# A change to a kernel

A Trainium2 kernel in raw Bass. Each change is traced through the code before it is run; then its result is given, and at the end why.

## The inputs

The reference program's inputs, by name, type and shape:

~~~text
x: float32 [128, 32, 128]
ctx_1024: float32 [128, 257, 128]
mask_BxS2_bk0: bool [128, 257]
mask_Bx1x1xS2_if1: int32 [128, 1, 1, 257]
L0_xattn_g1: float32 [128]
L0_xattn_b1: float32 [128]
L0_xattn_g2: float32 [128]
L0_xattn_b2: float32 [128]
L0_xattn_Wq: float32 [128, 1024]
L0_xattn_Wkv: float32 [128, 2048]
L0_xattn_Wout: float32 [1024, 128]
L0_attn_W_in: float32 [128, 128]
L0_attn_b_in: float32 [128]
L0_attn_W_gate: float32 [128, 128]
L0_attn_b_gate: float32 [128]
L0_attn_forget_lambda: float32 [128]
L0_ffn_w_gate: float32 [384, 128]
L0_ffn_w_up: float32 [384, 128]
L0_ffn_w_down: float32 [128, 384]
L1_xattn_W_q: float32 [128, 128]
L1_xattn_b_q: float32 [128]
L1_xattn_W_k: float32 [128, 128]
L1_xattn_b_k: float32 [128]
L1_xattn_W_v: float32 [128, 128]
L1_xattn_b_v: float32 [128]
L1_xattn_W_o: float32 [128, 128]
L1_xattn_b_o: float32 [128]
L1_attn_W_qkv: float32 [128, 384]
L1_attn_b_qkv: float32 [384]
L1_attn_W_proj: float32 [128, 128]
L1_attn_b_proj: float32 [128]
L1_ffn_gate_w: float32 [16, 128]
L1_ffn_w_gate_up: float32 [16, 128, 128]
L1_ffn_w_down: float32 [16, 64, 128]
L1_ffn_shared_w_gate: float32 [352, 128]
L1_ffn_shared_w_up: float32 [352, 128]
L1_ffn_shared_w_down: float32 [128, 352]
L1_ffn_shared_gate_w: float32 [1, 128]
~~~

## The kernel

This version passes the check below. Parts that the changes do not touch are left out, as marked.

~~~python
from contextlib import ExitStack
import numpy as np
import concourse.bass as bass
from concourse import mybir
F32 = mybir.dt.float32
BF16 = mybir.dt.bfloat16
F32R = mybir.dt.float32r
U8 = mybir.dt.uint8
I32 = mybir.dt.int32
ALU = mybir.AluOpType
ACT = mybir.ActivationFunctionType
AX = mybir.AxisListType
ds = bass.ds
P = 128
B, L, D = 128, 32, 128
N_CTX = 257
TOK = B * L
TILES = TOK // P
BPT = P // L
CH = 512
CHUNKS = TOK // CH
# ... lines 22 to 24 left out
GROUPS = 4
# ... lines 26 to 32 left out
NEG0 = 3e38
# ... lines 34 to 49 left out
def ln_stats(k, stack, name, extra=None):
# ... lines 51 to 54 left out
    mean, rstd, twice = tile("mean"), tile("rstd"), tile("twice")
# ... lines 56 to 95 left out
        def _(act):
            for n, root in enumerate((rstd,) if extra is None else (rstd, twice)):
                act.wait_ge(inv_ready, n + 1)
                nc.scalar.activation(root[:], inv[:], ACT.Sqrt).then_inc(root_ready, 1)
    return (mean, rstd) if extra is None else (mean, rstd, twice)
def layer_norm_T(k, name, yT):
    nc = k.nc
    with ExitStack() as stack:
        mean, rstd = ln_stats(k, stack, name)
        z = stack.enter_context(nc.sbuf_tensor(f"{name}_z", [P, 2, 4, D], F32))
        bank = [stack.enter_context(nc.psum_tensor(f"{name}_ps{u}", [P, CH], F32)) for u in range(2)]
        z_ready, turned, copied = k.sem(f"{name}_z_ready"), k.sem(f"{name}_turned"), k.sem(f"{name}_copied")
        with nc.Block() as block:
            @block.vector
            def _(dve):
                with dve.Fori(0, CHUNKS // 4) as g:
                    for i in range(4):
                        c, u = g * 4 + i, i % 2
                        dve.wait_ge(turned, c + 1)
                        for j in range(4):
                            t = c * 4 + j
                            last = nc.vector.tensor_scalar(z[:, u, j, :], k.x[:, ds(t * D, D)], mean[:, ds(t, 1)],
                                                           rstd[:, ds(t, 1)], ALU.subtract, ALU.mult)
                        last.then_inc(z_ready, 1)
            @block.tensor
            def _(pe):
                pe.sem_inc(turned, 2)
                with pe.Fori(0, CHUNKS // 4) as g:
                    for i in range(4):
                        c, u = g * 4 + i, i % 2
                        pe.wait_ge(z_ready, c + 1)
                        pe.wait_ge(copied, c + 1)
                        for j in range(4):
                            last = nc.tensor.transpose(bank[u][:, j * P:(j + 1) * P], z[:, u, j, :], k.ident[:])
                        last.then_inc(turned, 1)
            @block.scalar
            def _(act):
                act.sem_inc(copied, 2)
                with act.Fori(0, CHUNKS // 4) as g:
                    for i in range(4):
                        c, u = g * 4 + i, i % 2
                        act.wait_ge(turned, c + 3)
                        nc.scalar.activation(yT[:, ds(c * CH, CH)], bank[u][:], ACT.Copy).then_inc(copied, 1)
                act.wait_ge(copied, CHUNKS + 2)
def key_order(cols, kt):
    return cols.rearrange("p (j t c) -> p t c j", j=KEY_STEP, t=2)[:, kt]
def setup(k, io):
    nc = k.nc
    keep = k.keep
    sb = lambda name, shape, dt=F32: keep.enter_context(nc.sbuf_tensor(name, shape, dt))
    k.x = sb("x", [P, TILES * D])
    k.stats = sb("stats", [P, TILES + 1, 6])
    k.ident = sb("ident", [P, P])
# ... lines 149 to 151 left out
    k.zero = sb("zero", [P, 1])
# ... lines 153 to 161 left out
    k.bo, k.bproj = sb("bo", [P, D]), sb("bproj", [P, D])
    k.w_in, k.w_gate = sb("w_inT", [P, P]), sb("w_gateT", [P, P])
    k.wq1, k.wk1, k.wv1, k.wo1 = (sb(n, [P, P]) for n in ("wq1T", "wk1T", "wv1T", "wo1T"))
# ... lines 165 to 170 left out
    (k.b_in, k.b_gate, k.lam, k.bq1, k.bk1, k.bv1, k.bq2, k.bk2, k.bv2, k.g2c, k.b2c, k.shg) = (
        k.cols[:, j:j + 1] for j in range(ROWS))
    k.xattn0_weights = ExitStack()
    k.A, k.U = (k.xattn0_weights.enter_context(nc.sbuf_tensor(n, [P, H, P], F32)) for n in ("A", "U"))
    with ExitStack() as stack:
# ... lines 176 to 192 left out
        turned, copied = k.sem("weights_turned"), k.sem("weights_copied")
# ... lines 194 to 260 left out
            def _(sp):
                sp.dma_start(k.x[:].rearrange("p (t d) -> p t d", d=D),
                             io["x"].rearrange("(t b) l d -> (b l) t d", b=BPT)).then_inc(x_loaded, 16)
                for dst, src in first[1::2]:
                    sp.dma_start(dst, src).then_inc(first_loaded, 16)
                for dst, src in by_sync:
                    sp.dma_start(dst, src).then_inc(loaded, 16)
                sp.wait_ge(mask_ready, 2)
                sp.dma_start(k.keep0, m0b[:]).then_inc(mask_stored, 16)
                sp.dma_start(k.keep1, m1b[:]).then_inc(mask_stored, 16)
                sp.wait_ge(mask_stored, 32)
# ... lines 272 to 323 left out
            def _(act):
                for dst, src in first[0::2]:
                    act.dma_start(dst, src).then_inc(first_loaded, 16)
                for n in range(len(groups)):
                    act.wait_ge(turned, n + 1)
                    nc.scalar.activation(*filled(n), ACT.Copy).then_inc(copied, 1)
                act.wait_ge(copied, len(groups))
# ... lines 331 to 352 left out
def wait(eng, sem, count):
    if not isinstance(count, int) or count > 0:
        eng.wait_ge(sem, count)
# ... lines 356 to 358 left out
def run_steps(eng, step, lead, lag=0, rest=8):
    for s in range(-lead, 8):
        step(s // 8, s % 8)
    with eng.Fori(1, (B - rest) // 8) as g:
        for j in range(8):
            step(g, j)
    for s in range(B - rest, B + lag):
        step(s // 8, s % 8)
def live(g, j, ahead, n=B):
    return not isinstance(g, int) or 0 <= 8 * g + j + ahead < n
def xattn0_inputs(k, io, stack):
    nc = k.nc
    k.latT = stack.enter_context(nc.sbuf_tensor("latT", [P, TOK], F32))
    k.tailT = stack.enter_context(nc.sbuf_tensor("tailT", [P, B], F32))
    with ExitStack() as st:
        z2 = st.enter_context(nc.sbuf_tensor("lat_z2", [P, 2, 4, D], F32))
        lat = st.enter_context(nc.sbuf_tensor("lat_affine", [P, 2, 4, D], F32))
        tail = st.enter_context(nc.sbuf_tensor("ctx_tail_affine", [P, 2, D], F32))
        bank = [st.enter_context(nc.psum_tensor(f"lat_ps{u}", [P, CH], F32)) for u in range(2)]
        tail_ps = st.enter_context(nc.psum_tensor("lat_ps_tail", [P, P], F32))
        z2_ready, z2_act, turned, copied = k.sem("lat_z2_ready"), k.sem("lat_z2_act"), k.sem("lat_turned"), k.sem("lat_copied")
        offset, offset_ready = st.enter_context(nc.sbuf_tensor("lat_offset", [P, TILES], F32)), k.sem("lat_offset_ready")
        scaled, affine_ready, stored = k.sem("lat_scaled"), k.sem("lat_affine_ready"), [k.sem(f"lat_stored{u}") for u in range(2)]
        tail_z, tail_scaled, tail_turned, tail_stored = (k.sem(f"ctx_tail_{n}") for n in ("z", "scaled", "turned", "stored"))
        spread = lambda a: a[:].unsqueeze(1).broadcast_to([P, 4, D])
        k.latents_stored = [(tail_stored, 16)] + [(sem, 16 * CHUNKS // 2 + 16) for sem in stored]
        mean, rstd, twice = ln_stats(k, st, "lat_ln", k.ctx_tail[:])
# ... lines 386 to 408 left out
            def _(pool):
                pool.wait_ge(tail_z, 1)
                nc.gpsimd.tensor_tensor(tail[:, 0, :], tail[:, 0, :], k.g1[:], ALU.mult).then_inc(tail_scaled, 1)
                pool.wait_ge(tail_scaled, 1)
                nc.gpsimd.tensor_tensor(tail[:, 1, :], tail[:, 0, :], k.b1[:], ALU.add).then_inc(tail_scaled, 1)
                with pool.Fori(0, CHUNKS // 2) as g:
                    c = g * 2
                    for u in range(2):
                        pool.wait_ge(scaled, c + (u + 1))
                        nc.gpsimd.tensor_tensor(lat[:, u], lat[:, u], spread(k.b2), ALU.add).then_inc(affine_ready, 1)
# ... lines 419 to 458 left out
            def _(sp):
                for u in range(2):
                    sp.sem_inc(stored[u], 16)
                with sp.Fori(0, CHUNKS // 2) as g:
                    c = g * 2
                    for u in range(2):
                        sp.wait_ge(affine_ready, c + (u + 1))
                        sp.dma_start(k.lat_dram[ds((c + u) * CH, CH), :].rearrange("(t p) d -> p t d", p=P),
                                     lat[:, u]).then_inc(stored[u], 16)
                sp.wait_ge(tail_scaled, 2)
                sp.dma_start(k.ctx_tail_dram, tail[:, 1, :]).then_inc(tail_stored, 16)
def xattn0(k, io):
    nc = k.nc
    with ExitStack() as stack:
        xattn0_inputs(k, io, stack)
        sb = lambda name, shape, dt=F32: stack.enter_context(nc.sbuf_tensor(name, shape, dt))
        psum = lambda name: stack.enter_context(nc.psum_tensor(name, [P, CH], F32))
        sem = k.sem
        raw = sb("a_raw", [P, 4, 2, D])
        stats, mv = sb("a_stats", [P, 2, 2, 6]), sb("a_mv", [P, 2, 2, 2])
        var, rstd = sb("a_var", [P, 2, 2]), sb("a_rstd", [P, 2, 2])
        z = sb("a_z", [P, 2, 2, D])
        xn = sb("a_xn", [P, 8, 2, D])
        tail = sb("a_tail", [P, 8, D])
        xnT = sb("a_xnT", [P, 2, 8, even(KEYS0)], F32R)
        kept = sb("a_kept", [P, 2, BPT, N_CTX], BF16)
        bias = sb("a_bias", [P, 8, KEYS0])
# ... lines 486 to 493 left out
        score_ps = [psum(f"a_score{grp}") for grp in range(GROUPS)]
        out_ps = stack.enter_context(nc.psum_tensor("a_out", [P, 2, CH], F32))
        ctx_ps, q_ps = psum("a_ctx"), psum("a_q")
# ... lines 497 to 499 left out
        tail_loaded = [sem(f"a_tail_loaded{u}") for u in range(2)]
        stats_ready, mv_ready, var_ready, rstd_ready = sem("a_stats_ready"), sem("a_mv_ready"), sem("a_var_ready"), sem("a_rstd_ready")
        z_ready, scaled, xn_ready = sem("a_z_ready"), sem("a_scaled"), sem("a_xn_ready")
        ctx_turned, xnT_hi, xnT_ready, keys_hi, keys_ready = (sem(f"a_{n}") for n in ("ctx_turned", "xnT_hi", "xnT_ready", "tile_keys_hi", "tile_keys_ready"))
# ... lines 504 to 510 left out
        LEAD, LAG = 7, 1
# ... lines 512 to 520 left out
        with nc.Block() as block:
            @block.sync
            def _(sp):
                def load_raw(g, j):
                    sp.dma_start(raw[:, j % 4], io["ctx_1024"][ds(g * 8 + j, 1), 0:2 * P, :].rearrange(
                        "b (p t) d -> p (b t) d", t=2)).then_inc(raw_loaded[j % 4], 16)
# ... lines 527 to 562 left out
            def _(pool):
# ... lines 564 to 570 left out
                def step(g, j):
# ... lines 572 to 584 left out
                    if b == 2 and live(g, j, 6):
                        slots = slice(4 * u, 4 * u + 4)
# ... lines 587 to 775 left out
def rglru0(k, io):
    nc = k.nc
    with ExitStack() as stack:
        sb = lambda name, shape: stack.enter_context(nc.sbuf_tensor(name, shape, F32))
        psum = lambda name: stack.enter_context(nc.psum_tensor(name, [P, CH], F32))
        sem = k.sem
        yT = sb("r_yT", [P, TOK])
        mean, rstd = ln_stats(k, stack, "r_ln")
        z = stack.enter_context(nc.sbuf_tensor("r_ln_z", [P, 2, 4, D], F32))
        ln_ps = [psum("r_ln0"), psum("r_ln1")]
        z_ready, ln_turned, ln_copied = sem("r_ln_z_ready"), sem("r_ln_turned"), sem("r_ln_copied")
# ... lines 787 to 865 left out
            def _(pool):
                nc.gpsimd.memset(one[:], 1.0).then_inc(one_ready, 1)
                pool.sem_inc(rooted, 2)
                with pool.Fori(0, CHUNKS // 2) as g:
                    c = g * 2
                    for u in range(2):
                        a = alpha[:, ds((c + u) * CH, CH)]
                        pool.wait_ge(rooted, c + (u + 1))
                        nc.gpsimd.tensor_tensor(square[:, u], a, a, ALU.mult).then_inc(squared, 1)
                        pool.wait_ge(scanned, c + (u + 1))
                        nc.gpsimd.tensor_tensor(drive[:, u], gate_in[:, ds((c + u) * CH, CH)], yT[:, ds((c + u) * CH, CH)], ALU.mult)\
                            .then_inc(drive_ready, 1)
            @block.scalar
            def _(act):
                act.wait_ge(one_ready, 1)
                with act.Fori(0, CHUNKS // 2) as g:
                    c = g * 2
                    for u in range(2):
                        act.wait_ge(squared, c + (u + 1))
                        act.wait_ge(scanned, c + (u + 1))
                        nc.scalar.activation(beta[:, u], square[:, u], ACT.Identity, bias=one[:], scale=-1.0).then_inc(beta_ready, 1)
                        act.wait_ge(beta_ready, c + (u + 1))
                        nc.scalar.activation(beta[:, u], beta[:, u], ACT.Sqrt, bias=k.tiny[:]).then_inc(rooted, 1)
# ... lines 889 to 924 left out
            def _(pe):
                pe.sem_inc(turned, 2)
                with pe.Fori(0, CHUNKS // 2) as g:
                    c = g * 2
                    for u in range(2):
                        pe.wait_ge(scanned, c + (u + 3))
                        pe.wait_ge(added, c + 1)
                        for j in range(4):
                            last = nc.tensor.transpose(hT_ps[u][:, j * P:(j + 1) * P], h[:, u, j * P:(j + 1) * P], k.ident[:])
                        last.then_inc(turned, 1)
def tensor_scale(k, name, stack, maxima, factor=None):
# ... lines 936 to 964 left out
            def _(pe):
                pe.wait_ge(chain, 2)
                for t in range(n):
                    last = nc.tensor.transpose(rows_ps[:, t * P:(t + 1) * P], rows[:, t, :], k.ident[:])
                last.then_inc(turned, 1)
    return [(q[:, 2, t:t + 1], q[:, 3, t:t + 1]) for t in range(n)]
def ffn0(k, io):
    nc = k.nc
    with ExitStack() as stack:
        sb = lambda name, shape: stack.enter_context(nc.sbuf_tensor(name, shape, F32))
        sem = k.sem
        yT = sb("f_yT", [P, TOK])
# ... lines 977 to 984 left out
        with ExitStack() as st:
# ... lines 986 to 991 left out
            copied = {"up": sem("f_up_copied"), "gate": sem("f_gate_copied")}
# ... lines 993 to 1049 left out
                def _(pool):
                    with pool.Fori(0, CHUNKS) as c:
                        cols = ds(c * CH, CH)
                        wait_apart(k, pool, y_hi, c + 1)
                        nc.gpsimd.tensor_tensor(y[:, LO, cols], yT[:, cols], y[:, HI, cols], ALU.subtract).then_inc(y_lo, 1)
                @block.tensor
                def _(pe):
                    pe.wait_ge(w_lo, 2)
                    with pe.Fori(0, CHUNKS) as c:
                        pe.wait_ge(y_lo, c + 1)
                        for n, t, ps, w in sides:
                            for j in range(FB0):
                                pe.wait_ge(copied[n], c * FB0 + (j + 1))
                                for p, (a, b) in enumerate(PASSES):
                                    last = nc.tensor.matmul(ps[j][:], w[:, a, j * P:(j + 1) * P], y[:, b, ds(c * CH, CH)],
                                                            start=(p == 0), stop=(p == len(PASSES) - 1))
                                last.then_inc(done[n], 1)
# ... lines 1067 to 1076 left out
                def step(n, u):
                    static = isinstance(n, int)
                    if not static or n + 2 < ITEMS:
                        nc.scalar.activation(item(all_gate, n + 2), item(all_gate, n + 2), ACT.Identity, bias=k.rne[:], scale=gate_inv)\
                            .then_inc(g_scaled, 1)
                    if not static or n >= 0:
                        if not static or n >= 3:
                            act.wait_ge(gs_ready, n - 2)
                        wait_apart(k, act, g_ready, n + 1)
                        nc.scalar.activation(part[:, u, :], item(all_gate, n), ACT.Sigmoid, scale=gate_step).then_inc(sig_ready, 1)
# ... lines 1087 to 1094 left out
            def _(pool):
                with pool.Fori(0, ITEMS) as n:
                    wait_apart(k, pool, g_scaled, n + 1)
                    nc.gpsimd.tensor_tensor(item(all_gate, n), item(all_gate, n), k.minus_rne[:].broadcast_to([P, W]), ALU.add)\
                        .then_inc(g_ready, 1)
# ... lines 1100 to 1128 left out
        with nc.Block() as block:
            @block.scalar
            def _(act):
                with act.Fori(0, ITEMS // 2) as g:
                    for u in range(2):
                        n = g * 2 + u
                        nc.scalar.activation(item(all_up, n), item(all_up, n), ACT.Identity, bias=k.rne[:], scale=up_inv).then_inc(up_scaled, 1)
                        nc.scalar.activation(item(all_gate, n), item(all_gate, n), ACT.Identity, bias=k.rne[:], scale=gs_inv)\
                            .then_inc(gs_scaled, 1)
            @block.gpsimd
            def _(pool):
                with pool.Fori(0, ITEMS // 2) as g:
                    for u in range(2):
                        n = g * 2 + u
                        wait_apart(k, pool, up_scaled, n + 1)
                        nc.gpsimd.tensor_tensor(item(all_up, n), item(all_up, n), k.minus_rne[:].broadcast_to([P, W]), ALU.add)\
                            .then_inc(up_ready, 1)
# ... lines 1146 to 1167 left out
        down_ps, turn_ps = ([stack.enter_context(nc.psum_tensor(f"f_{n}{u}", [P, CH], F32)) for u in range(2)] for n in ("down", "turn"))
        x_stats_ready, o_scaled, o_quantised, down_done, down_copied, turned, added = (
            sem(f"f_{n}") for n in ("x_stats_ready", "o_scaled", "o_quantised", "down_done", "down_copied", "turned", "added"))
        with nc.Block() as block:
            @block.scalar
            def _(act):
                def scale_o(c):
                    o = up[:, :, ds(c * CH, CH)]
                    nc.scalar.activation(o, o, ACT.Identity, bias=k.rne[:], scale=o_inv).then_inc(o_scaled, 1)
                def two_chunks(c, more):
                    for u in range(2):
# ... lines 1179 to 1182 left out
                        nc.scalar.activation(part[:, u, 0:CH], down_ps[u][:], ACT.Copy).then_inc(down_copied, 1)
# ... lines 1184 to 1215 left out
            def _(pe):
# ... lines 1217 to 1223 left out
                with pe.Fori(0, CHUNKS // 2) as g:
# ... lines 1225 to 1227 left out
                    for u in range(2):
                        pe.wait_ge(down_copied, c + (u + 2))
                        pe.wait_ge(added, c + 1)
                        for j in range(4):
                            last = nc.tensor.transpose(turn_ps[u][:, j * P:(j + 1) * P], part[:, u, j * P:(j + 1) * P], k.ident[:])
                        last.then_inc(turned, 1)
def xattn1(k, io):
    nc = k.nc
    sem = k.sem
    with ExitStack() as stack:
# ... lines 1238 to 1319 stand in the diff
        kept = sb("b_kept", [P, 2, BPT, N_CTX], BF16)
        bias = sb("b_bias", [P, 8, N_CTX])
        v_rows = sb("b_v_rows", [P, 2, BPT, D])
        qbd = sb("b_qbd", [P, 2, BPT, HG, L])
        kT = sb("b_kT", [P, 8, N_CTX])
        v = sb("b_v", [P, 8, 2, D])
        neg = sb("b_neg", [P, 2, GROUPS, N_CTX])
        nmax = sb("b_nmax", [P, 2, GROUPS])
        prob = sb("b_prob", [P, 4, GROUPS, N_CTX])
        rsum, rinv = sb("b_rsum", [P, 8, GROUPS]), sb("b_rinv", [P, 8, GROUPS])
        blocks, probT = sb("b_blocks", [P, 2, KEY_STEP, 2, 2, GROUPS, L]), sb("b_probT", [P, 2, 4, 2, 2, GROUPS, L])
        last_part = sb("b_last_part", [P, 8, D])
        weight = sb("b_weight", [P, 2, D])
        own = sb("b_own", [P, 2, HG, BPT, L])
        psum = lambda name: stack.enter_context(nc.psum_tensor(name, [P, CH], F32))
# ... lines 1335 to 1340 stand in the diff
        in_turned, in_copied, keys_ready, q_ready = sem("b_in_turned"), sem("b_in_copied"), sem("b_tile_keys_ready"), sem("b_q_ready")
        k_done, k_ready, v_done, v_ready = (sem(f"b_{n}") for n in ("k_done", "k_ready", "v_done", "v_ready"))
        scored, masked, exped, rinv_ready = (sem(f"b_{n}") for n in ("scored", "masked", "exped", "rinv_ready"))
        blocks_ready, probT_loaded = sem("b_blocks_ready"), [sem(f"b_probT_loaded{u}") for u in range(2)]
        out_ready, weight_ready, last_ready, own_ready, proj_ready, x_added = (
# ... lines 1346 to 1351 stand in the diff
            return j // 2 % 2
        def pair_loads(g, j):
            return (g * 2 + (j // 4 + 1)) * 64
        with nc.Block() as block:
            @block.sync
            def _(sp):
                def load_raw(first, slot):
                    sp.dma_start(raw[:, slot:slot + 2].rearrange("p b t d -> p b (t d)"), io["ctx_1024"][ds(first, 2), 0:2 * P, :].rearrange(
                        "b (p t) d -> p b (t d)", t=2)).then_inc(raw_loaded[slot // 2], 16)
                def load_kept(t, u):
                    sp.dma_start(kept[:, u], k.keep1[ds(t * BPT, BPT), :].unsqueeze(0).broadcast_to([P, BPT, N_CTX]))\
                        .then_inc(kept_loaded[u], 16)
                def load_v_rows(t, u):
                    sp.dma_start(v_rows[:, u], k.v_tail_dram[ds(t * BPT, BPT), :].unsqueeze(0).broadcast_to([P, BPT, D]))\
# ... lines 1366 to 1373 left out
                def step(g, j):
                    s, t, u, b = g * 8 + j, tile_of(g, j), j // 4, j % 4
                    if j % 2 == 0 and live(g, j, 10):
                        wait(sp, in_turned, s + 4)
                        load_raw(g * 8 + (j + 10), (j + 10) % 8)
                    if j % 2 == 1 and live(g, j, 4):
                        spread_pair(g, j)
                    if b == 1 and live(g, j, 15):
                        wait(sp, keys_ready, t + 3)
                        load_kept(t + 4, u)
# ... lines 1384 to 1403 stand in the diff
                        ALU.mult).then_inc(q_ready, 1)
                def step(g, j):
                    s, t, u, b = g * 8 + j, tile_of(g, j), j // 4, j % 4
                    if live(g, j, 1):
                        pool.wait_ge(rinv_ready, s + 2)
                        wait(pool, out_ready, s)
                        nc.gpsimd.tensor_tensor(weight[:, (j + 1) % 2].rearrange("p (g f) -> p g f", g=GROUPS),
                                                k.own_value[:].rearrange("p (g f) -> p g f", g=GROUPS),
                                                rinv[:, (j + 1) % 8, :].unsqueeze(2).broadcast_to([P, GROUPS, L]), ALU.mult).then_inc(weight_ready, 1)
                    if live(g, j, 4):
# ... lines 1414 to 1417 left out
                        nc.gpsimd.tensor_tensor(last_part[:, (j + 4) % 8].rearrange("p (g f) -> p g f", g=GROUPS),
                                                v_rows[:, rows, n].rearrange("p (g f) -> p g f", g=GROUPS),
                                                prob[:, n, :, N_CTX - 1:N_CTX].broadcast_to([P, GROUPS, L]), ALU.mult).then_inc(last_ready, 1)
                    if b == 0 and live(g, j, 8):
                        wait(pool, scored, (t + 1) * BPT)
                        queries(t + 2, u)
                    if b == 3 and live(g, j, 9):
# ... lines 1425 to 1434 stand in the diff
                def mask(g, j, grp):
                    s, n, par = g * 8 + j, (j + 5) % 8, (j + 1) % 2
                    if grp == 0:
                        if n % 4 == 0:
                            dve.wait_ge(keys_ready, tile_of(g, j, 5) + 1)
# ... lines 1440 to 1442 left out
                    nc.vector.tensor_tensor_reduce(
                        out=neg[:, par, grp, :], in0=score_ps[grp][:, 0:N_CTX], in1=bias[:, n, :], scale=-DH1 ** -0.5,
# ... lines 1445 to 1452 left out
                def step(g, j):
                    s, t, u, b = g * 8 + j, tile_of(g, j), j // 4, j % 4
                    if live(g, j, -1):
# ... lines 1456 to 1459 left out
                        nc.vector.tensor_tensor(own[:, (j - 1) // 4 % 2, :, (j - 1) % 4, :], out_ps[:, 0:P].rearrange("p (h l) -> p h l", l=L),
# ... lines 1461 to 1471 left out
                        tile_stats(k, t - 1).then_inc(x_stats_ready, 1)
                    if live(g, j, 4):
                        n = (j + 4) % 8
                        dve.wait_ge(exped, (s + 5) * 4)
# ... lines 1476 to 1481 stand in the diff
            def _(act):
                def exp(g, j, grp):
                    s, par = g * 8 + j, (j + 1) % 2
                    act.wait_ge(masked, s * 4 + (21 + grp))
                    nc.scalar.activation(prob[:, (j + 5) % 4, grp, :], neg[:, par, grp, :], ACT.Exp, bias=nmax[:, par, grp:grp + 1],
# ... lines 1487 to 1495 left out
                def copy_keys(g, j):
                    if live(g, j, 6):
                        act.wait_ge(k_done, g * 8 + j + 7)
                        nc.scalar.activation(kT[:, (j + 6) % 8, 0:2 * P], k_ps[:, 0:2 * P], ACT.Identity, bias=k.bk1).then_inc(k_ready, 1)
                def copy_values(g, j):
                    if live(g, j, 6):
                        act.wait_ge(v_done, g * 8 + j + 7)
                        nc.scalar.activation(v[:, (j + 6) % 8], v_ps[:, 0:2 * P].rearrange("p (t d) -> p t d", d=D), ACT.Copy)\
                            .then_inc(v_ready, 1)
                def step(g, j):
# ... lines 1506 to 1508 left out
                    if live(g, j, 7) or live(g, j, 0):
                        first = W0 if live(g, j, 0) else C0
                        end = C0 + 2 * P if live(g, j, 7) else C0
                        act.wait_ge(in_turned, s + 8)
                        nc.scalar.activation(turned_in[:, (j + 7) % 8, first:end], in_ps[:, first:end], ACT.Copy).then_inc(in_copied, 1)
# ... lines 1514 to 1520 stand in the diff
                    s, n, tile = g * 8 + j, (j + 5) % 4, (j + 5) // 4 % 2
                    pe.wait_ge(k_ready, s + 6)
                    if n == 0:
                        pe.wait_ge(q_ready, tile_of(g, j, 5) + 1)
                        pe.wait_ge(keys_ready, tile_of(g, j, 5) + 1)
# ... lines 1526 to 1528 left out
                    for grp in range(GROUPS):
                        rows = slice(grp * 32, grp * 32 + 32)
                        last = nc.tensor.matmul(score_ps[grp][:, 0:N_CTX], qbd[rows, tile, n], kT[rows, (j + 5) % 8, :], start=True, stop=True)
                    last.then_inc(scored, 1)
                def values(g, j, kt):
                    if kt == 0:
                        pe.wait_ge(probT_loaded[pair_slot(j)], pair_loads(g, j))
                    for grp in range(GROUPS):
                        rows = slice(grp * 32, grp * 32 + 32)
                        last = nc.tensor.matmul(out_ps[rows, 0:P], v[:, j, kt, rows], probT[:, pair_slot(j), :, j % 2, kt, grp, :],
                                                start=False, stop=(kt == 1), skip_group_check=True)
                    return last
                def step(g, j):
# ... lines 1542 to 1545 left out
                    if live(g, j, 6):
# ... lines 1547 to 1549 left out
                        nc.tensor.matmul(k_ps[:, 0:2 * P].rearrange("p (j t c) -> p t c j", j=KEY_STEP, t=2), k.wk1[:], turned_in[:, n, C0:C0 + 2 * P],
                                         start=True, stop=True).then_inc(k_done, 1)
# ... lines 1552 to 1562 left out
                    if b == 0 and live(g, j, -1):
                        pe.wait_ge(own_ready, s)
                        for h in range(HG):
                            last = nc.tensor.matmul(proj_ps, own[:, 1 - u, h].rearrange("p b l -> p (b l)"), k.wo1[:],
                                                    start=(h == 0), stop=(h == HG - 1))
                        last.then_inc(proj_ready, 1)
                    if here:
                        wait(pe, own_ready, s)
                        pe.wait_ge(last_ready, s + 1)
                        nc.tensor.matmul(out_ps[:, 0:P], last_part[:, j % 8], k.ident[:], is_transpose=True, start=True, stop=False,
                                         skip_group_check=True)
                    if live(g, j, 6):
                        n = (j + 6) % 8
                        wait(pe, v_ready, s + 6)
                        for kt in range(2):
                            last = nc.tensor.matmul(v_ps[:, kt * D:(kt + 1) * D], turned_in[:, n, C0 + kt * P:C0 + (kt + 1) * P], k.wv1[:],
                                                    start=True, stop=True)
                        last.then_inc(v_done, 1)
# ... lines 1581 to 1587 stand in the diff
    with eng.Fori(1, TILES // 4 - 2) as g:
        for u in range(4):
            step(g, u)
    for t in range(TILES - 8, TILES + lag):
        step(t // 4, t % 4)
def live_tile(g, u, ahead):
    return not isinstance(g, int) or 0 <= 4 * g + u + ahead < TILES
def attn1(k, io):
    nc = k.nc
    sem = k.sem
    POOL_HEADS = 12
    split, loads = moe_weights(k, io)
    with ExitStack() as stack:
        sb = lambda name, shape, dt=F32: stack.enter_context(nc.sbuf_tensor(name, shape, dt))
        psum = lambda name: stack.enter_context(nc.psum_tensor(name, [P, CH], F32))
        w_raw = sb("m_w_raw", [P, 3, E_N * E_FF])
        mean, rstd = ln_stats(k, stack, "s_ln")
# ... lines 1605 to 1612 left out
        y_ps, qk_ps, v_ps, turn_ps, out_ps, proj_ps = (psum(f"s_{n}_ps") for n in ("y", "qk", "v", "turn", "out", "proj"))
        score_ps = [psum("s_score0"), psum("s_score1")]
        rows_ready, z_ready, y_turned, y_ready, qk_done, q_ready, keys_ready, spread_pool, spread_act, v_done, v_ready, biased = (
            sem(f"s_{n}") for n in ("rows_ready", "z_ready", "y_turned", "y_ready", "qk_done", "q_ready", "keys_ready", "spread_pool",
# ... lines 1617 to 1623 left out
        LEAD, LAG = 5, 2
        row_wide = lambda a, n: a.unsqueeze(2).broadcast_to([P, H, n])
        with nc.Block() as block:
            @block.sync
            def _(sp):
                for target, source in loads:
                    sp.dma_start(target(w_raw), source).then_inc(w_loaded, 16)
                sp.wait_ge(w_loaded, 16 * len(loads))
            @block.gpsimd
            def _(pool):
                def step(g, u):
                    t = g * 4 + u
                    if live_tile(g, u, 2):
                        n = u % 2
                        wait(pool, keys_ready, t + 3)
# ... lines 1639 to 1644 left out
                    if live_tile(g, u, 4):
                        xt = k.x[:, ds((t + 4) * D, D)]
                        wait(pool, z_ready, t + 5)
                        nc.gpsimd.tensor_tensor(xt, xt, k.bproj[:], ALU.add).then_inc(biased, 1)
                run_tiles(pool, step, LEAD, LAG)
                for n, (halves, w) in enumerate(split):
                    pool.wait_ge(w_hi, n + 1)
                    nc.gpsimd.tensor_tensor(halves(LO), w(w_raw), halves(HI), ALU.subtract).then_inc(w_lo, 1)
                pool.wait_ge(w_lo, len(split))
            @block.vector
            def _(dve):
                def step(g, u):
                    t = g * 4 + u
                    if live_tile(g, u, 1):
# ... lines 1659 to 1664 left out
                        nc.vector.tensor_tensor(shifted[:, n], scores, row_wide(rmax[:], L), ALU.subtract).then_inc(shift_ready, 1)
# ... lines 1666 to 1670 left out
                    if live_tile(g, u, 5):
                        wait(dve, y_turned, t + 4)
                        nc.vector.tensor_scalar(z[:, (u + 1) % 2], k.x[:, ds((t + 5) * D, D)], mean[:, ds(t + 5, 1)],
                                                rstd[:, ds(t + 5, 1)], ALU.subtract, ALU.mult).then_inc(z_ready, 1)
                    if live_tile(g, u, 3):
                        dve.wait_ge(v_done, t + 4)
                        nc.vector.tensor_tensor(v[:, (u + 3) % 4], v_ps[:].rearrange("p (b d) -> p b d", d=D),
                                                k.own_value[:].unsqueeze(1).broadcast_to([P, BPT, D]), ALU.mult).then_inc(v_ready, 1)
# ... lines 1679 to 1694 left out
                nc.vector.tensor_copy(query_row[:].rearrange("p (b l) -> p b l", l=L),
                                      k.ident[0:L, 0:L].unsqueeze(1).broadcast_to([L, BPT, L])).then_inc(rows_ready, 1)
                nc.vector.tensor_copy(mask_row[:], k.fenwick[0:L, :].unsqueeze(1).broadcast_to([L, H, L])).then_inc(rows_ready, 1)
# ... lines 1698 to 1700 left out
            def _(act):
                def step(g, u):
                    t = g * 4 + u
                    if live_tile(g, u, 4):
                        act.wait_ge(y_turned, t + 5)
                        nc.scalar.activation(y[:, u], y_ps[:, 0:P].rearrange("p (b l) -> p b l", l=L).unsqueeze(2).broadcast_to([P, BPT, HG, L]),
                                             ACT.Copy).then_inc(y_ready, 1)
                    if live_tile(g, u, 2):
                        n = u % 2
                        act.wait_ge(keys_ready, t + 3)
# ... lines 1711 to 1715 left out
                    if live_tile(g, u, 0):
                        act.wait_ge(turned, t + 1)
                        nc.scalar.activation(probT[:].rearrange("p g q -> p (g q)"), turn_ps[:], ACT.Copy).then_inc(probT_ready, 1)
                    if live_tile(g, u, 1):
# ... lines 1720 to 1722 left out
                        nc.scalar.activation(expd[:, n], shifted[:, n], ACT.Exp, scale=DH1 ** -0.5).then_inc(exped, 1)
                    if live_tile(g, u, 3):
# ... lines 1725 to 1728 left out
                        nc.scalar.activation(q[:, n], qk_ps[:, 0:P], ACT.Identity, bias=k.bq2).then_inc(q_ready, 1)
                        nc.scalar.activation(keys[:, n], qk_ps[:, P:2 * P], ACT.Identity, bias=k.bk2).then_inc(keys_ready, 1)
                    if live_tile(g, u, -1):
                        act.wait_ge(out_turned, t)
                        nc.scalar.activation(oT[:], proj_ps[:, 0:P], ACT.Identity, bias=k.bv2).then_inc(oT_ready, 1)
                    if isinstance(g, int) and (-1 <= t < 4 or TILES - 8 <= t < TILES - 3):
                        n = t + 1 if t < 4 else t - (TILES - 8) + 5
                        act.wait_ge(w_loaded, 16 * len(loads))
                        nc.scalar.activation(split[n][0](HI), split[n][1](w_raw), ACT.Copy).then_inc(w_hi, 1)
                run_tiles(act, step, LEAD, LAG)
            @block.tensor
            def _(pe):
                def step(g, u):
                    t = g * 4 + u
                    if live_tile(g, u, 4):
                        pe.wait_ge(z_ready, t + 5)
# ... lines 1745 to 1798 left out
        last = nc.tensor.matmul(out, w(a), x(b), start=(start and n == 0), stop=(stop and n == len(PASSES) - 1))
# ... lines 1800 to 1805 left out
    last = SH_BLOCKS[2][1]
# ... lines 1807 to 1819 left out
def moe1(k, io):
    nc = k.nc
    sem = k.sem
# ... lines 1823 to 1825 left out
    GRP = CH // P
# ... lines 1827 to 1829 left out
    with ExitStack() as stack:
        sb = lambda name, shape, dt=F32: stack.enter_context(nc.sbuf_tensor(name, shape, dt))
        mean, rstd = ln_stats(k, stack, "m_ln")
        z, yT = sb("m_z", [P, 2, GRP, D]), sb("m_yT", [P, 2, CH])
# ... lines 1834 to 1842 left out
        psum = lambda name: stack.enter_context(nc.psum_tensor(name, [P, CH], F32))
        act_in, mul_in = ([psum(f"m_{n}{u}") for u in range(2)] for n in ("g", "h"))
        gated_ps, expert_ps, shared_ps, turn_ps = (psum(f"m_{n}") for n in ("gated", "expert", "shared", "turn"))
        ln_ps, token_ps = (expert_ps, shared_ps), (gated_ps, turn_ps)
# ... lines 1847 to 1850 left out
        z_act, z_dve, z_turned, copied, y_hi, y_lo, routed, gathered, offset_ready, comb_zeroed = (
# ... lines 1852 to 2027 left out
            def _(pool):
                def step(g, i):
                    n, c, j = place(g, i)
                    u = i % 2
                    if after(g, i, 1):
                        r1 = rows((j - 1) % ITEMS)
                        h = hidden[slot(i - 1)]
                        pool.wait_ge(hi_ready, n)
                        nc.gpsimd.tensor_tensor(h[0:r1, LO, :], full[0:r1, 1 - u, :], h[0:r1, HI, :], ALU.subtract).then_inc(lo_ready, 1)
                nc.gpsimd.memset(comb[:], 0.0).then_inc(comb_zeroed, 1)
                run(pool, step)
# ... lines 2039 to 2160 left out
def build(nc, io, out):
# ... lines 2162 to 2165 left out
    def sem(name):
        k.in_use.append(nc.alloc_semaphore(name=name))
        return k.in_use[-1]
    k.sem = sem
# ... lines 2170 to 2174 left out
    k.v_tail_dram = nc.dram_tensor("ctx_tail_values", [B, D], F32, kind="Internal").ap()
# ... lines 2176 to 2191 left out
        def _(sp):
            sp.dma_start(out.rearrange("(t b) l d -> (b l) t d", b=BPT),
                         k.x[:].rearrange("p (t d) -> p t d", d=D)).then_inc(stored, 16)
            sp.wait_ge(stored, 16)
# ... lines 2196 to 2209 left out
        step = 1
# ... lines 2211 to 2223 left out
    arrays, io = {}, {}
# ... lines 2225 to 2229 left out
        io[name] = nc.dram_tensor(f"in_{name}", a.shape, _mybir.dt.from_np(a.dtype), kind="ExternalInput").ap()
# ... lines 2231 to 2234 left out
~~~

## The check

Each version is built for the chip and then run in the instruction-level simulator with its race detector on. The run must end, and the outputs must be finite and agree with the reference within bounds. A version can fail by a data race, a semaphore race, a deadlock, NaN or inf, wrong values, a read of memory that it has not written, or a refusal by the build. The simulator fills memory that was never written with NaN and refuses most reads of bytes that still belong to an earlier tile. The race detector takes semaphore waits and drains, with what follows from them, as order. Queue order serves between TensorE's matmuls and transposes, except in the row-tile case below; on another engine it does not order a compute instruction's write after an earlier compute instruction's read, whatever the distance. It also counts as data races, when nothing orders them, two engines on one PSUM bank and 32-partition quadrant, reads included; two matmuls from different row tiles of one tiling mode into one bank and quadrant; and two Pool instructions in which different Q7 cores both read or both write the same 16 partitions, the cores being counted from each operand's start partition. A wait on an engine's compute instruction covers its earlier compute instructions. Most reads of SBUF or PSUM bytes last written under another tensor's name are refused, padding included.

## Change 1, to the kernel above

~~~diff
--- before.py
+++ after.py
@@ -1238,82 +1238,15 @@
         sb = lambda name, shape, dt=F32: stack.enter_context(nc.sbuf_tensor(name, shape, dt))
         q_all = sb("b_q", [P, TOK])
         k_tail = sb("b_k_tail", [P, B])
-        with ExitStack() as st:
-            yT = st.enter_context(nc.sbuf_tensor("b_yT", [P, TOK], F32))
-            mean, rstd = ln_stats(k, st, "b_ln")
-            z = st.enter_context(nc.sbuf_tensor("b_ln_z", [P, 2, 4, D], F32))
-            ln_ps = [st.enter_context(nc.psum_tensor(f"b_ln_ps{u}", [P, CH], F32)) for u in range(2)]
-            z_ready, ln_turned, ln_copied = sem("b_ln_z_ready"), sem("b_ln_turned"), sem("b_ln_copied")
-            tail, v_tail = (st.enter_context(nc.sbuf_tensor(n, [B, D], F32)) for n in ("b_tail", "b_v_tail"))
-            q_ps = [st.enter_context(nc.psum_tensor(f"b_q_ps{u}", [P, CH], F32)) for u in range(2)]
-            tail_ps, v_ps, bv_ps = (st.enter_context(nc.psum_tensor(n, [P, P], F32)) for n in ("b_tail_ps", "b_v_tail_ps", "b_bv_ps"))
-            tailT = st.enter_context(nc.sbuf_tensor("b_tailT", [P, B], F32))
-            bv = st.enter_context(nc.sbuf_tensor("b_bv", [P, P], F32))
-            projected, copied, tail_loaded, tail_turned, tail_ready, v_done, v_copied, v_stored, bv_ready, bv_done, bo_ready, k_done, k_copied = (
-                sem(f"b_pre_{n}") for n in ("projected", "copied", "tail_loaded", "tail_turned", "tail_ready", "v_done",
-                                            "v_copied", "v_stored", "bv_ready", "bv_done", "bo_ready", "k_done", "k_copied"))
-            with nc.Block() as block:
-                @block.sync
-                def _(sp):
-                    sp.dma_start(tail[:], io["ctx_1024"][:, N_CTX - 1, :]).then_inc(tail_loaded, 16)
-                    sp.wait_ge(v_copied, 1)
-                    sp.dma_start(k.v_tail_dram, v_tail[:]).then_inc(v_stored, 16)
-                    sp.wait_ge(v_stored, 16)
-                @block.tensor
-                def _(pe):
-                    def queries(c):
-                        pe.wait_ge(ln_copied, c + 1)
-                        wait(pe, copied, c - 1)
-                        nc.tensor.matmul(q_ps[c % 2][:], k.wq1[:], yT[:, c * CH:(c + 1) * CH], start=True, stop=True).then_inc(projected, 1)
-                    for c in range(CHUNKS):
-                        pe.wait_ge(z_ready, c + 1)
-                        wait(pe, ln_copied, c - 1)
-                        for j in range(4):
-                            last = nc.tensor.transpose(ln_ps[c % 2][:, j * P:(j + 1) * P], z[:, c % 2, j, :], k.ident[:])
-                        last.then_inc(ln_turned, 1)
-                        if c > 0:
-                            queries(c - 1)
-                        if c == 4:
-                            pe.wait_ge(tail_loaded, 16)
-                            nc.tensor.transpose(tail_ps[:], tail[:], k.ident[:]).then_inc(tail_turned, 1)
-                            pe.wait_ge(bv_ready, 1)
-                            nc.tensor.matmul(bv_ps[:], bv[:], k.wo1[:], start=True, stop=True).then_inc(bv_done, 1)
-                    pe.wait_ge(tail_ready, 1)
-                    nc.tensor.matmul(v_ps[:], tailT[:], k.wv1[:], start=True, stop=True).then_inc(v_done, 1)
-                    nc.tensor.matmul(tail_ps[:], k.wk1[:], tailT[:], start=True, stop=True).then_inc(k_done, 1)
-                    queries(CHUNKS - 1)
-                @block.scalar
-                def _(act):
-                    def queries(c):
-                        act.wait_ge(projected, c + 1)
-                        nc.scalar.activation(q_all[:, c * CH:(c + 1) * CH], q_ps[c % 2][:], ACT.Identity, bias=k.bq1).then_inc(copied, 1)
-                    for c in range(CHUNKS):
-                        act.wait_ge(ln_turned, c + 1)
-                        nc.scalar.activation(yT[:, c * CH:(c + 1) * CH], ln_ps[c % 2][:], ACT.Copy).then_inc(ln_copied, 1)
-                        if c > 0:
-                            queries(c - 1)
-                    queries(CHUNKS - 1)
-                    act.wait_ge(copied, CHUNKS)
-                @block.vector
-                def _(dve):
-                    nc.vector.tensor_copy(bv[:], k.bv1.broadcast_to([P, P])).then_inc(bv_ready, 1)
-                    for c in range(CHUNKS):
-                        wait(dve, ln_turned, c - 1)
-                        for j in range(4):
-                            t = c * 4 + j
-                            last = nc.vector.tensor_scalar(z[:, c % 2, j, :], k.x[:, t * D:(t + 1) * D], mean[:, t:t + 1],
-                                                           rstd[:, t:t + 1], ALU.subtract, ALU.mult)
-                        last.then_inc(z_ready, 1)
-                    dve.wait_ge(tail_turned, 1)
-                    nc.vector.tensor_copy(tailT[:], tail_ps[:]).then_inc(tail_ready, 1)
-                    dve.wait_ge(v_done, 1)
-                    nc.vector.tensor_copy(v_tail[:], v_ps[:]).then_inc(v_copied, 1)
-                    dve.wait_ge(bv_done, 1)
-                    nc.vector.tensor_tensor(k.bo[:], bv_ps[:], k.bo[:], ALU.add).then_inc(bo_ready, 1)
-                    dve.wait_ge(k_done, 1)
-                    nc.vector.tensor_scalar(k_tail[:], tail_ps[:], k.bk1, None, ALU.add).then_inc(k_copied, 1)
-                    dve.wait_ge(bo_ready, 1)
-                    dve.wait_ge(k_copied, 1)
+        mean, rstd = ln_stats(k, stack, "b_ln")
+        z, yT = sb("b_ln_z", [P, 2, 4, D]), sb("b_yT", [P, 2, CH])
+        tail, v_tail = sb("b_tail", [B, D]), sb("b_v_tail", [B, D])
+        tailT, bv = sb("b_tailT", [P, B]), sb("b_bv", [P, P])
+        first_exp = sb("b_first_exp", [P, 1])
+        z_ready, ln_turned, ln_copied = sem("b_ln_z_ready"), sem("b_ln_turned"), sem("b_ln_copied")
+        projected, copied, tail_loaded, tail_turned, tail_ready, tail_v_done, v_copied, v_stored, bv_ready, bv_done, bo_ready, tail_k_done, k_copied = (
+            sem(f"b_pre_{n}") for n in ("projected", "copied", "tail_loaded", "tail_turned", "tail_ready", "v_done",
+                                        "v_copied", "v_stored", "bv_ready", "bv_done", "bo_ready", "k_done", "k_copied"))
         raw = sb("b_raw", [P, 8, 2, D])
         W0, C0 = 0, P
         turned_in = sb("b_turned_in", [P, 8, 3 * P])
@@ -1335,6 +1268,8 @@
         score_ps = [psum(f"b_score{g}") for g in range(GROUPS)]
         k_ps, v_ps = psum("b_k"), psum("b_v_ps")
         out_ps, in_ps = psum("b_out"), psum("b_in")
+        ln_ps, q_ps = score_ps[0:2], score_ps[2:4]
+        tail_ps, tail_v_ps, bv_ps = (out_ps[:, n * P:(n + 1) * P] for n in range(3))
         proj_ps = score_ps[GROUPS - 1][:, 3 * P:4 * P]
         raw_loaded = [sem(f"b_raw_loaded{j}") for j in range(4)]
         kept_loaded, v_rows_loaded = ([sem(f"b_{n}_loaded{u}") for u in range(2)] for n in ("kept", "v_rows"))
@@ -1346,6 +1281,7 @@
             sem(f"b_{n}") for n in ("out_ready", "weight_ready", "last_ready", "own_ready", "proj_ready", "x_added"))
         x_stats_ready, biased = sem("b_x_stats_ready"), sem("b_biased")
         LEAD, LAG, REST = 7, 1, 16
+        EARLY = {5: 1, 7: 2}
         def tile_of(g, j, ahead=0):
             return g * 2 + (j + ahead) // 4
         def pair_slot(j):
@@ -1384,20 +1320,26 @@
                     if b == 0 and live(g, j, 8):
                         wait(sp, last_ready, (t + 1) * BPT)
                         load_v_rows(t + 2, u)
+                sp.dma_start(tail[:], io["ctx_1024"][:, N_CTX - 1, :]).then_inc(tail_loaded, 16)
+                load_raw(0, 0)
                 load_kept(0, 0)
+                load_raw(2, 2)
                 load_kept(1, 1)
-                load_raw(0, 0)
-                load_raw(2, 2)
+                sp.wait_ge(v_copied, 1)
+                sp.dma_start(k.v_tail_dram, v_tail[:]).then_inc(v_stored, 16)
+                sp.wait_ge(v_stored, 16)
                 load_v_rows(0, 0)
                 run_steps(sp, step, LEAD, 0, REST)
             @block.gpsimd
             def _(pool):
                 def keys(t, u, loads):
                     slots = slice(4 * u, 4 * u + 4)
-                    nc.gpsimd.tensor_copy(kT[:, slots, N_CTX - 1:N_CTX], k_tail[:, ds(t * BPT, BPT)].unsqueeze(2))
                     wait_apart(k, pool, kept_loaded[u], loads * 16)
-                    nc.gpsimd.tensor_scalar(bias[:, slots, :], kept[:, u], NEG0, -NEG0, ALU.mult, ALU.add).then_inc(keys_ready, 1)
+                    nc.gpsimd.tensor_scalar(bias[:, slots, :], kept[:, u], NEG0, -NEG0, ALU.mult, ALU.add)
+                    pool.wait_ge(k_copied, 1)
+                    nc.gpsimd.tensor_copy(kT[:, slots, N_CTX - 1:N_CTX], k_tail[:, ds(t * BPT, BPT)].unsqueeze(2)).then_inc(keys_ready, 1)
                 def queries(t, u):
+                    pool.wait_ge(copied, t // 4 + 1 if isinstance(t, int) else CHUNKS)
                     nc.gpsimd.tensor_tensor(
                         qbd[:, u], q_all[:, ds(t * P, P)].rearrange("p (b l) -> p b l", l=L).unsqueeze(2).broadcast_to([P, BPT, HG, L]),
                         k.head_in_group4[:].rearrange("p (b h) -> p b h", h=HG).unsqueeze(3).broadcast_to([P, BPT, HG, L]),
@@ -1425,10 +1367,12 @@
                         wait(pool, masked, (t + 2) * BPT * GROUPS)
                         keys(t + 3, 1 - u, g + ((u + 3) // 2 + 1))
                     if b == 2 and live(g, j, 0):
+                        pool.wait_ge(bo_ready, 1)
+                        pool.wait_ge(z_ready, CHUNKS)
                         xt = k.x[:, ds(t * D, D)]
                         nc.gpsimd.tensor_tensor(xt, xt, k.bo[:], ALU.add).then_inc(biased, 1)
+                queries(0, 0)
                 keys(0, 0, 1)
-                queries(0, 0)
                 run_steps(pool, step, LEAD, LAG, REST)
             @block.vector
             def _(dve):
@@ -1476,6 +1420,24 @@
                         wait(dve, weight_ready, s - 3)
                         nc.vector.reciprocal(rinv[:, n, :], rsum[:, n, :]).then_inc(rinv_ready, 1)
                         turn_blocks(g, j)
+                nc.vector.tensor_copy(bv[:], k.bv1.broadcast_to([P, P])).then_inc(bv_ready, 1)
+                for c in range(CHUNKS):
+                    wait(dve, ln_turned, c - 1)
+                    for j in range(4):
+                        t = c * 4 + j
+                        last = nc.vector.tensor_scalar(z[:, c % 2, j, :], k.x[:, t * D:(t + 1) * D], mean[:, t:t + 1],
+                                                       rstd[:, t:t + 1], ALU.subtract, ALU.mult)
+                    last.then_inc(z_ready, 1)
+                    if c == 4:
+                        dve.wait_ge(tail_turned, 1)
+                        nc.vector.tensor_copy(tailT[:], tail_ps).then_inc(tail_ready, 1)
+                    if c == 6:
+                        dve.wait_ge(tail_v_done, 1)
+                        nc.vector.tensor_copy(v_tail[:], tail_v_ps).then_inc(v_copied, 1)
+                        dve.wait_ge(tail_k_done, 1)
+                        nc.vector.tensor_scalar(k_tail[:], tail_ps, k.bk1, None, ALU.add).then_inc(k_copied, 1)
+                        dve.wait_ge(bv_done, 1)
+                        nc.vector.tensor_tensor(k.bo[:], bv_ps, k.bo[:], ALU.add).then_inc(bo_ready, 1)
                 run_steps(dve, step, LEAD, LAG, REST)
                 dve.wait_ge(x_stats_ready, TILES)
             @block.scalar
@@ -1514,7 +1476,20 @@
                     exps(g, j, (1,))
                     copy_values(g, j)
                     exps(g, j, (2, 3))
-                run_steps(act, step, LEAD, LAG, REST)
+                def queries(c):
+                    act.wait_ge(projected, c + 1)
+                    nc.scalar.activation(q_all[:, c * CH:(c + 1) * CH], q_ps[c % 2][:], ACT.Identity, bias=k.bq1).then_inc(copied, 1)
+                nc.scalar.activation(first_exp[:], k.zero[:], ACT.Exp)
+                for c in range(CHUNKS):
+                    act.wait_ge(ln_turned, c + 1)
+                    wait(act, projected, c - 1)
+                    nc.scalar.activation(yT[:, c % 2, :], ln_ps[c % 2][:], ACT.Copy).then_inc(ln_copied, 1)
+                    if c > 0:
+                        queries(c - 1)
+                    if c in EARLY:
+                        step(-1, EARLY[c])
+                queries(CHUNKS - 1)
+                run_steps(act, step, LEAD - len(EARLY), LAG, REST)
             @block.tensor
             def _(pe):
                 def score(g, j):
@@ -1581,7 +1556,32 @@
                     if here:
                         values(g, j, 0)
                         values(g, j, 1).then_inc(out_ready, 1)
-                run_steps(pe, step, LEAD, LAG, REST)
+                def queries(c):
+                    pe.wait_ge(ln_copied, c + 1)
+                    wait(pe, copied, c - 1)
+                    nc.tensor.matmul(q_ps[c % 2][:], k.wq1[:], yT[:, c % 2, :], start=True, stop=True).then_inc(projected, 1)
+                for c in range(CHUNKS):
+                    pe.wait_ge(z_ready, c + 1)
+                    wait(pe, ln_copied, c - 1)
+                    for j in range(4):
+                        last = nc.tensor.transpose(ln_ps[c % 2][:, j * P:(j + 1) * P], z[:, c % 2, j, :], k.ident[:])
+                    last.then_inc(ln_turned, 1)
+                    if c > 0:
+                        queries(c - 1)
+                    if c == 3:
+                        pe.wait_ge(tail_loaded, 16)
+                        nc.tensor.transpose(tail_ps, tail[:], k.ident[:]).then_inc(tail_turned, 1)
+                    if c == 5:
+                        pe.wait_ge(tail_ready, 1)
+                        nc.tensor.matmul(tail_v_ps, tailT[:], k.wv1[:], start=True, stop=True).then_inc(tail_v_done, 1)
+                        nc.tensor.matmul(tail_ps, k.wk1[:], tailT[:], start=True, stop=True).then_inc(tail_k_done, 1)
+                        pe.wait_ge(bv_ready, 1)
+                        nc.tensor.matmul(bv_ps, bv[:], k.wo1[:], start=True, stop=True).then_inc(bv_done, 1)
+                    if c in EARLY:
+                        step(-1, EARLY[c])
+                queries(CHUNKS - 1)
+                pe.wait_ge(copied, CHUNKS)
+                run_steps(pe, step, LEAD - len(EARLY), LAG, REST)
 def run_tiles(eng, step, lead, lag):
     for t in range(-lead, 4):
         step(t // 4, t % 4)
~~~

### Trace

1. Hunks in order.
- The separate preamble block is removed (yT `[P, TOK]`, z, own PSUM banks). Its tensors move into the main stack; `yT` becomes `[P, 2, CH]`; `first_exp` is new.
- PSUM aliases: `ln_ps = score_ps[0:2]`, `q_ps = score_ps[2:4]`, and `tail_ps, tail_v_ps, bv_ps` are three 128-column parts of `out_ps`.
- `EARLY = {5: 1, 7: 2}`.
- sync: tail load, reordered raw/kept loads, and the v_tail store before `load_v_rows(0, 0)`.
- Pool: `keys` reordered with waits on `k_copied`, `queries` waits on `copied`, the x bias waits on `bo_ready` and `z_ready`, and `queries(0, 0)` comes before `keys(0, 0, 1)`.
- DVE, ACT, PE: the chunk loop runs before `run_steps`; ACT and PE run two early steps.

2. Space. SBUF per partition drops the 16 KiB yT and adds a 4 KiB yT, 4 KiB z, and about 2 KiB of small tiles beside the main tensors. The main tensors now coexist with `ln_stats` scratch and these. Whether `ln_stats` enters large scratch into `stack` is in lines 56 to 95. The total cannot be formed. PSUM: score 4, k, v, out, in make 8 banks, unchanged.

3. Early steps: which are skipped? `run_steps` with LEAD 7 ran s = -7..-1, so (g, j) = (-1, 1)..(-1, 7). With LEAD-2 = 5 it starts at s = -5, (-1, 3). The early ones are `step(-1, 1)` and `step(-1, 2)`. So PE and ACT run exactly the same step set.

4. What does the PE early step (-1, 1), s = -7, do? `live(g, j, 7)` gives 0: turning inputs of batch 0 into `in_ps`. `live(g, j, 6)` gives -1: not live. Score at +5 gives -2: its guard is in left-out lines. At (-1, 2), s = -6: batch 1 turned, and batch 0 keys (`k_ps`) and values (`v_ps`). These banks are `in_ps`, `k_ps`, `v_ps`, disjoint from score and out. `last_part` transpose under `here` (ahead 0) is not live. So no bank clash.

5. ACT early steps: `copy_keys(-1, 1)`: live 6 is false. At (-1, 2): waits `k_done` >= -8+2+7 = 1, written by the PE's step at c == 7. The turned copy waits `in_turned >= s + 8` = 1 at c == 5 and 2 at c == 7. `exps` at +5 is s = -2, -1: not live, provided its guard follows `live(g, j, 5)`; lines 1487 to 1495 are left out.
In the PE step at (-1, 2), s = -6, keys need `in_copied` of batch 0, raised in ACT's c == 5 step. Values wait `v_ready, s + 6` = 0: skipped by `wait`.

6. Deadlock between PE and ACT at the early points. PE c=5: transposes 5, `queries(4)` (waits `ln_copied` 5, `copied` 3), then tail work, then step. ACT at c=5: `ln_turned` 6, `projected` 4, copy, `queries(4)` waits `projected` 5, then step waits `in_turned` 1. PE tail work at c=5 waits `tail_ready`. DVE issues that after z of chunk 4, waiting `tail_turned`, which PE raises at c=3. That closes. DVE's z for c=5 waits `ln_turned` 4, done before; fine.
PE c=6 waits `z_ready` 7; DVE at c=6 waits `ln_turned` 5, done. DVE then waits `tail_v_done`, raised by PE at c=5, where the tail work before it waits only for `tail_ready`. Closed. DVE z for c=7 follows. PE early step at c=5 waits raw_loaded[0]: sync issues `load_raw(0, 0)` unconditionally before any blocking wait. Step (-1, 2) turns batch 1, in the same pair load. Fine.

7. Sync: `sp.wait_ge(v_copied, 1)` needs DVE c=6, which needs PE c=5. PE by then needs tail and raw 0 only, both issued earlier. Before `run_steps`, are raw pairs 4 and 6 issued? In sync, `step` at s=-7 (j=1) calls `spread_pair` only when live 4; j even at s=-6: live(10) gives batch 4, waiting `in_turned, s+4` = -2, skipped. PE needs batches 0 and 1 only by c=7. No cycle.

8. Pool: `queries(0, 0)` waits `copied` >= 0//4+1 = 1; chunk 0 covers tokens 0..511, tiles 0..3. Correct. `queries(t + 2, u)` at g = -1 has integers; in the Fori it waits CHUNKS = 8 with TOK 4096/512 = 8. Negative t: at (-1, 4), t = -1, `queries(1, 1)` waits 1. Does `copied` ever exceed 8? Only eight increments, all by ACT. No semaphore race.
`keys(0,0,1)` waits `kept_loaded`, then `k_copied` 1. `keys` lost the semaphore on the `tensor_scalar`; the later `tensor_copy` carries it, and the check says a wait on an engine's compute instruction covers its earlier compute instructions. The rest: `kept` is re-used after `keys_ready` (sync), covered also.

9. Does the Pool `bias`/`kT` reordering meet the neighbours? The scalar `keys_ready` count stays one per tile. `kT` column 256 is written against PE reads; guarded by `masked, (t+2)*16`, later than `scored`. Order unaffected.
`k_tail` is written by DVE `tensor_scalar(k_tail[:], tail_ps, ...)`; the wait is `k_copied`. `q_all` by ACT, wait `copied`. Both are followed.

10. x bias by Pool versus z reads by DVE: `z_ready >= CHUNKS` covers all z reads of x. `bo_ready` covers `k.bo`. DVE itself writes `k.bo` once. Then DVE reads x in later steps through `biased`, as formerly. `ln_stats` reads end in its own Block.

11. PSUM bank `out_ps` (all quadrants). PE tail transpose at c=3; DVE reads `tail_ps` at c=4 after `tail_turned`. PE at c=5: first waits `tail_ready`, so DVE's read is done. Then PE writes `tail_v_ps`, `tail_ps`, `bv_ps` in the same bank: three writes, with `tail_v_done`, `tail_k_done`, `bv_done` increments.
DVE waits `tail_v_done` 1 and then reads `tail_v_ps`. Is the PE's matmul into `tail_ps`, the same bank, ordered with that read? `tail_v_done` is incremented by the first matmul only. The second, `nc.tensor.matmul(tail_ps, k.wk1[:], tailT[:], ...)`, is issued right after, with no wait on `v_copied`. DVE may read bank `out_ps` while PE writes it. The PSUM page: TensorE write and VectorE read on one bank and quadrant collide even at disjoint columns, and the check counts such a pair as a race.

12. Could something else order it? The DVE read at c=6 follows its z for c=6, which waits `ln_turned` >= 5, that is PE's chunk 4 transposes, which precede the c=5 tail matmuls. Nothing makes DVE wait for PE's later work before `tail_v_done`. Next, `dve.wait_ge(tail_k_done, 1)` precedes the `tail_ps` read but not the `tail_v_ps` read. And the bv matmul waits only `bv_ready`, raised at the very start of DVE. So the `tail_ps` read by `k_tail` also overlaps the `bv_ps` matmul: PE does not wait for `k_copied`, and DVE waits for `bv_done` only afterwards. Two unordered pairs in one bank.

13. The removed code had `tail_ps`, `v_ps`, `bv_ps` as three separate `[P, P]` PSUM tensors, so these orders were harmless there. PSUM tensors each in one bank would make 7 banks; that fits.

14. Remaining places. `ln_ps` is score bank 0/1: PE c+2 waits `ln_copied` c+1, closing the ACT read. `q_ps` waits `copied`, before write; final `pe.wait_ge(copied, CHUNKS)` closes the scores. `yT[:, c % 2]` is overwritten after `projected, c - 1`, that is chunk c-2 done. z slot: DVE waits `ln_turned, c - 1`. `out_ps` first main write waits `last_ready`, whose Pool chain passes `load_v_rows` after the v_tail store; `bv_ps` is read before DVE's `run_steps`. `first_exp` has no reader; `k.zero` comes from setup. v_tail DRAM is stored and awaited before the v_rows load.

15. Weighing: the build and the semaphore counts look sound, and no cycle was found. The `out_ps` sharing leaves the DVE read of `tail_v_ps` unordered with PE's `tail_ps` and `bv_ps` matmuls, and the `tail_ps` read unordered with `bv_ps`. A detector that works from semaphore order would report it on any schedule. Space is the remaining unknown. The forecast is a data race on the `out_ps` bank.

Verdict before the run: it fails with a data race (chance of passing: 6 in 100).

### Result

The version failed with a data race.

~~~text
PsumBankConflict: PSUM bank conflict (core 0): DVE READ(b_out) and the earlier PE WRITE(b_out) both use PSUM bank 6, partitions 0-31, and nothing orders them: the earlier instruction is PE instruction #4049 and engine DVE is only synchronized with PE instructions through #4047.
Prior Instruction I-8725 :  PE Matmult wait:S[b_pre_bv_ready]>=1 out=[dt.float32@b_out_set+256:[[512, 128], [1, 128]]] in=[dt.float32@wo1T_set:[[128, 128], [1, 128]], dt.float32@b_bv_set:[[128, 128], [1, 128]]] start_tensor_calc=True stop_tensor_calc=True tile_size=(128, 128) tile_position=(0, 0)  update:S[b_pre_bv_done]++1
Current Instruction I-7152 : DVE TensorCopy wait:S[b_pre_v_done]>=1 out=[dt.float32@b_v_tail_set:[[128, 128], [1, 128]]] in=[dt.float32@b_out_set+128:[[512, 128], [1, 128]]]  update:S[b_pre_v_copied]++1
~~~

## Trying a fix

Steps 11 and 12 found it. The DVE copy I-7152 waits `b_pre_v_done`, covering PE through #4047, while #4049, I-8725, writes `b_out_set+256` in bank 6. All three reads must follow `bv_done`, so that wait moves first and also covers the `tail_ps` read.

~~~diff
--- before.py
+++ after.py
@@ -1434,8 +1434,8 @@
                     if c == 6:
                         dve.wait_ge(tail_v_done, 1)
+                        dve.wait_ge(bv_done, 1)
                         nc.vector.tensor_copy(v_tail[:], tail_v_ps).then_inc(v_copied, 1)
                         dve.wait_ge(tail_k_done, 1)
                         nc.vector.tensor_scalar(k_tail[:], tail_ps, k.bk1, None, ALU.add).then_inc(k_copied, 1)
-                        dve.wait_ge(bv_done, 1)
                         nc.vector.tensor_tensor(k.bo[:], bv_ps, k.bo[:], ALU.add).then_inc(bo_ready, 1)
                 run_steps(dve, step, LEAD, LAG, REST)
~~~

The bias matmul is the last of the three tail matmuls, so its completion covers all PE writes to the bank before DVE reads it. It needs only `tail_ready` and `bv_ready`, both raised earlier by DVE, so no cycle forms. The next write to `out_ps` waits `last_ready`, which likely follows DVE's masks and so these reads. The counts are unchanged; the remaining risk is a hidden fault in left-out lines or the early steps. Chance of passing: 86 in 100.

The patched version passed the check.

The pass confirms the cause: with `bv_done` awaited first, all three matmuls precede all three reads. This cures the fault. It gives up overlaps that one bank does not allow: the `tail_v_ps` read with the two later matmuls, and the `tail_ps` read with the third. "All three reads must follow `bv_done`" is stricter than the rule: PE could instead wait for `v_copied` before the second matmul and for `k_copied` before the third, which was not run. "It needs only `tail_ready` and `bv_ready`" omits PE's earlier waits in queue order, such as `copied` 3. That `last_ready` follows the masks was a guess at left-out lines. The patched version was not run on a chip.

## Why change 1 failed

By the Trainium skill's PSUM page, a TensorE write and a VectorE read of one bank and quadrant collide even at disjoint columns. The order must therefore cover every write that may be in flight into the bank. Before the change, each of the three tail tensors had its own `psum_tensor`, so a wait for the matmul that wrote a tensor was enough.

On a chip the overlap, if it occurs, raises `PSUM_COLLISION` and mostly gives the reader wrong data, by that page. How often it would occur is not run.

The trace in hindsight. The forecast of a data race was right. Steps 11 and 12 decided it; the `bv_ps` write against the `tail_v_ps` read, which step 15 names, is the reported pair. Step 12's "Two unordered pairs" is one short: it leaves out that very pair, and step 15 covers all three.

Step 13's 7 banks, at one bank for each tensor, are for the removed block (two `ln_ps`, two `q_ps` and the three tail tensors) but do not carry over to the new stack. That stack already has score 4, k, v, out and in, 8 banks, as step 2 counts, and `out_ps` is still needed there; three further banks would make 11.

Steps 2, 4, 5 and 14 rested partly on left-out lines, step 14 for the chain behind `last_ready`. The pass of the patched version settles the space doubt and the early-step doubts, in the simulator.

To carry over. When separate PSUM tensors become column slices of one bank, check that each read by another engine is ordered against every matmul into that bank and quadrant, not just after the one that wrote its columns: either the reader waits for the matmul, or the matmul waits for the read.
